# A change to a kernel

A Trainium2 kernel in Tile for eight cores. Each change is traced through the code before it is run; then its result is given, and at the end why.

## The inputs

From the reference program:

~~~python
kernel_name = 'mk_decoder_preln_d1_seqx_r8_3c0315'
~~~

The reference program's inputs, by name, type and shape, before any split over the cores:

~~~text
x: bfloat16 [8, 128, 512]
ctx_4096: bfloat16 [8, 128, 512]
L0_attn_W_in: bfloat16 [2048, 512]
L0_attn_conv_w: bfloat16 [1024, 4]
L0_attn_conv_b: bfloat16 [1024]
L0_attn_W_x: bfloat16 [64, 1024]
L0_attn_W_dt: bfloat16 [1024, 32]
L0_attn_b_dt: bfloat16 [1024]
L0_attn_A_log: bfloat16 [1024, 16]
L0_attn_D: bfloat16 [1024]
L0_attn_W_out: bfloat16 [512, 1024]
L0_xattn_Wq: bfloat16 [4096, 512]
L0_xattn_Wk: bfloat16 [1024, 512]
L0_xattn_Wv: bfloat16 [1024, 512]
L0_xattn_Wd: bfloat16 [512, 4096]
L0_ffn_A_w: bfloat16 [512, 512]
L0_ffn_B_w: bfloat16 [512, 512]
L0_ffn_Wq_w: bfloat16 [16, 512]
L0_ffn_keys: bfloat16 [64, 16]
~~~

## The kernel

This version passes the check below.

~~~python
from concourse import mybir
import concourse.bass as bass
from concourse.libnrt import PhysicalAddress, get_dma_mask_from_physical, logical_to_physical_core_id
from concourse.masks import make_identity
AF = mybir.ActivationFunctionType
ALU = mybir.AluOpType
AX = mybir.AxisListType
BF = mybir.dt.bfloat16
F32 = mybir.dt.float32
PSUM = bass.MemoryType.PSUM
NEG = -1.0e30
GM = 3
SC_ = 128.0 ** -0.5
T = 128
CORES = ("core_a", "core_b", "hbm")
def input_shard_spec():
    return {"x": (CORES, None, None), "ctx_4096": (CORES, None, None)}
def kernel(tc, ins, outs):
    nc = tc.nc
    with tc.tile_pool(name="const", bufs=1) as cp, tc.tile_pool(name="accp", bufs=1, space=PSUM) as accp:
        _body(tc, nc, ins, outs, cp, accp)
def pairs(ap, n):
    return ap.unsqueeze(2).to_broadcast([128, n, 64, 2])
def _body(tc, nc, ins, outs, cp, accp):
    V, S, G, PE = nc.vector, nc.scalar, nc.gpsimd, nc.tensor
    SY = nc.sync
    p1_pool = tc.tile_pool(name="phase1", bufs=1)
    p1 = p1_pool.__enter__()
    ET = mybir.EngineType
    sched = tc.manual_schedule(engines={ET.PE, ET.Activation, ET.DVE, ET.Pool})
    sched.__enter__()
    x_in = cp.tile([T, 512], BF, name="x_in")
    SY.dma_start(x_in[:], ins["x"][0])
    w_in = p1.tile([128, 4, 2048], BF, name="w_in")
    def load_win(j):
        SY.dma_start_transpose(w_in[:, :, j * 512:(j + 1) * 512], ins["L0_attn_W_in"][j * 512:(j + 1) * 512, :])
    cb8 = p1.tile([8, 128], BF, name="cb8")
    S.dma_start(cb8[:], ins["L0_attn_conv_b"].rearrange("(b p) -> b p", p=128))
    cw8 = p1.tile([8, 128, 4], BF, name="cw8")
    S.dma_start(cw8[:], ins["L0_attn_conv_w"].rearrange("(b p) k -> b p k", p=128))
    wdt = p1.tile([128, 8, 32], BF, name="wdt")
    S.dma_start(wdt[:], ins["L0_attn_W_dt"].rearrange("(p j) r -> p j r", j=8))
    load_win(0)
    load_win(1)
    al = p1.tile([128, 8, 16], BF, name="al")
    SY.dma_start(al[:], ins["L0_attn_A_log"].rearrange("(b p) n -> p b n", p=128))
    wx = p1.tile([128, 8, 64], BF, name="wx")
    SY.dma_start_transpose(wx[:], ins["L0_attn_W_x"][:, :])
    load_win(2)
    wdtT = p1.tile([33, 1024], BF, name="wdtT")
    SY.dma_start(wdtT[32:33, :], ins["L0_attn_b_dt"].rearrange("(o c) -> o c", o=1))
    dsk8 = p1.tile([8, 128], BF, name="dsk8")
    SY.dma_start(dsk8[:], ins["L0_attn_D"].rearrange("(b p) -> b p", p=128))
    load_win(3)
    wr_q = cp.tile([16, 512], BF, name="wr_q")
    keys = cp.tile([64, 16], BF, name="keys")
    ctxT = cp.tile([128, 4, T], BF, name="ctxT")
    SY.dma_start_transpose(ctxT[:], ins["ctx_4096"][0])
    wk = cp.tile([128, 4, 1024], BF, name="wk")
    SY.dma_start_transpose(wk[:], ins["L0_xattn_Wk"][:, :])
    wout = p1.tile([128, 8, 512], BF, name="wout")
    SY.dma_start_transpose(wout[:], ins["L0_attn_W_out"][:, :])
    SY.dma_start(wr_q[:], ins["L0_ffn_Wq_w"][:, :])
    SY.dma_start(keys[:], ins["L0_ffn_keys"][:, :])
    wv = cp.tile([128, 4, 1024], BF, name="wv")
    SY.dma_start_transpose(wv[:], ins["L0_xattn_Wv"][:, :])
    wqn = p1.tile([128, 4 * GM, 512], BF, name="wqn")
    SY.dma_start(wqn[:], ins["L0_xattn_Wq"][0:GM * 512, :].rearrange("(h p) d -> p h d", p=128))
    wq = cp.tile([128, 4, 4096 - GM * 512], BF, name="wq")
    nq = (4096 - GM * 512) // 2
    for i in range(2):
        SY.dma_start_transpose(wq[:, :, i * nq:(i + 1) * nq], ins["L0_xattn_Wq"][GM * 512 + i * nq:GM * 512 + (i + 1) * nq, :])
    wd = cp.tile([128, 32, 512], BF, name="wd")
    for i in range(2):
        SY.dma_start_transpose(wd[:, i * 16:(i + 1) * 16, :], ins["L0_xattn_Wd"][:, i * 2048:(i + 1) * 2048])
    aw = cp.tile([128, 4, 512], BF, name="aw")
    SY.dma_start_transpose(aw[:], ins["L0_ffn_A_w"][:, :])
    bw = cp.tile([128, 4, 512], BF, name="bw")
    SY.dma_start_transpose(bw[:], ins["L0_ffn_B_w"][:, :])
    ident = cp.tile([128, 128], BF, name="ident")
    make_identity(nc, ident[:])
    ident_b = ident[:].rearrange("p (l t) -> p l t", t=2).unsqueeze(1)
    mask = cp.tile([128, 128], BF, name="mask")
    G.memset(mask[:], 0.0)
    G.affine_select(out=mask[:], in_=mask[:], compare_op=ALU.is_ge, fill=NEG, base=0,
                    pattern=[[-1, 128]], channel_multiplier=1)
    oneh = p1.tile([8, 8, 128], BF, name="oneh")
    G.memset(oneh[:], 1.0)
    G.affine_select(out=oneh[:], in_=oneh[:], compare_op=ALU.is_equal, fill=0.0, base=0,
                    pattern=[[-1, 8], [0, 128]], channel_multiplier=1)
    wz = cp.tile([128, 512], BF, name="wz")
    V.memset(wz[:], 0.0)
    nhalf = cp.tile([128, 4], F32, name="nhalf")
    V.memset(nhalf[:], -0.5)
    onesr = cp.tile([1, 128], BF, name="onesr")
    V.memset(onesr[:], 1.0)
    xpad = p1.tile([128, 8, T + 3], BF, name="xpad")
    V.memset(xpad[:, :, 0:3], 0.0)
    tsT = cp.tile([33, T], BF, name="tsT")
    V.memset(tsT[32:33, :], 1.0)
    epsr = cp.tile([1, 1], BF, name="epsr")
    V.memset(epsr[:], (32 * 1e-6) ** 0.5)
    dA = []
    for i in range(6):
        t = p1.tile([128, 4, T], F32, name=f"dA{i}")
        V.memset(t[:, :, 0:1], 0.0)
        dA.append(t)
    def layernorm_T(srcs, dstT, psA, psB, tag, gain=1.0, scaled=True):
        st = cp.tile([T, 12], F32, name=f"st_{tag}")
        mv = cp.tile([T, 2], F32, name=f"mv_{tag}")
        ve = cp.tile([T, 1], F32, name=f"ve_{tag}")
        rs = cp.tile([T, 1], F32, name=f"rs_{tag}")
        nb = cp.tile([T, 1], F32, name=f"nb_{tag}")
        xa = cp.tile([T, 256], BF, name=f"xa_{tag}")
        xb = cp.tile([T, 256], BF, name=f"xb_{tag}")
        V.bn_stats(st[:, 0:6], srcs[0])
        V.bn_stats(st[:, 6:12], srcs[1])
        V.bn_aggr(mv[:], st[:])
        if scaled:
            V.tensor_scalar(ve[:], mv[:, 1:2], 1e-5, None, op0=ALU.add)
            G.tensor_tensor(rs[:], ve[:], nhalf[:, 0:1], op=ALU.pow)
            V.scalar_tensor_tensor(nb[:], mv[:, 0:1], -1.0, rs[:], op0=ALU.mult, op1=ALU.mult)
            S.activation(xb[:], srcs[1], AF.Identity, bias=nb[:], scale=rs[:])
            V.tensor_scalar(xa[:], srcs[0], mv[:, 0:1], rs[:], op0=ALU.subtract, op1=ALU.mult)
        else:
            V.tensor_scalar(nb[:], mv[:, 0:1], -1.0, None, op0=ALU.mult)
            S.activation(xb[:], srcs[1], AF.Identity, bias=nb[:])
            V.tensor_scalar(xa[:], srcs[0], mv[:, 0:1], None, op0=ALU.subtract)
            V.tensor_scalar(ve[:], mv[:, 1:2], 1e-5, None, op0=ALU.add)
            G.tensor_tensor(rs[:], ve[:], nhalf[:, 0:1], op=ALU.pow)
        for x_, ps in ((xa, psA), (xb, psB)):
            for k in range(2):
                PE.transpose(ps[:, k, :], x_[:, k * 128:(k + 1) * 128], ident[:])
        V.tensor_scalar(dstT[:, 0:2, :], psA[:], gain, None, op0=ALU.mult)
        S.mul(dstT[:, 2:4, :], psB[:], gain)
        return rs
    def warm(ps, n):
        for _ in range(n):
            PE.matmul(ps, wz[:, 0:128], wz[:], start=True, stop=True)
    u = p1.tile([128, 8, T], BF, name="u")
    sg = p1.tile([128, 8, T], BF, name="sg")
    uT = p1.tile([T, 8, 128], BF, name="uT")
    xnT = p1.tile([128, 4, T], BF, name="xnT")
    dB = p1.tile([T, 16, T], BF, name="dB")
    Cbc = p1.tile([128, 16, T], BF, name="Cbc")
    negA = cp.tile([128, 8, 16], F32, name="negA")
    diag_cw = p1.tile([128, 32, 128], BF, name="diag_cw")
    diag_D = p1.tile([128, 8, 128], BF, name="diag_D")
    KT = cp.tile([128, 8, T], BF, name="KT")
    VV = cp.tile([T, 8, 128], BF, name="VV")
    QK = cp.tile([128, GM, 4, 4, T], BF, name="QK")
    wrT = cp.tile([128, 4, 64], BF, name="wrT")
    th = p1.tile([128, 4, T], BF, name="th")
    dtu = p1.tile([128, 8, T], BF, name="dtu")
    bankA = accp.tile([T, 512], F32, name="bankA")
    bankB = accp.tile([T, 512], F32, name="bankB")
    acc = [bankA[:, 0:256], bankB[:, 0:256]]
    def acc_mm(lhsT, rhs, start=False, stop=False):
        for j in range(2):
            PE.matmul(acc[j], lhsT, rhs[:, j * 256:(j + 1) * 256], start=start, stop=stop, skip_group_check=True)
    dt_pool = tc.tile_pool(name="dtp", bufs=1, space=PSUM)
    dtp = dt_pool.__enter__()
    dtPs = [dtp.tile([128, 4, T], F32, name=f"dtP{j}") for j in range(2)]
    wp_pool = tc.tile_pool(name="wp", bufs=3, space=PSUM)
    wpp = wp_pool.__enter__()
    pp = ptp = wpp
    if True:
        warm(bankA[:], 8)
        for h in range(2):
            PE.matmul(dtPs[h][:], cb8[:], oneh[:, h * 4:(h + 1) * 4, :], start=True, stop=False, skip_group_check=True)
        trA = ptp.tile([128, 2, T], BF, name="trA", tag="w")
        trB = ptp.tile([128, 2, T], BF, name="trB", tag="w")
        layernorm_T([x_in[:, 0:256], x_in[:, 256:512]], xnT, trA, trB, "a")
        prs = []
        def proj(h):
            pr = pp.tile([128, 4, T], F32, name="pr", tag="w")
            for b in range(4):
                for k in range(4):
                    c = (h * 4 + b) * 128
                    PE.matmul(pr[:, b, :], w_in[:, k, c:c + 128], xnT[:, k, :], start=(k == 0), stop=(k == 3))
            prs.append(pr)
        cst = ptp.tile([128, 4, 8], BF, name="cst", tag="w")
        for k in range(4):
            PE.transpose(cst[:, k, :], cw8[:, :, k], ident[0:8, 0:8])
        cw2 = p1.tile([128, 8, 4, 2], BF, name="cw2")
        V.tensor_copy(cw2[:], cst[:].rearrange("p k b -> p b k").unsqueeze(3).to_broadcast([128, 8, 4, 2]))
        cw2f = cw2[:].rearrange("p b k t -> p (b k) t")
        proj(0)
        def diag_build(h):
            V.tensor_tensor(diag_cw[:, h * 16:(h + 1) * 16, :].rearrange("p n (l t) -> p n l t", t=2),
                            ident_b.to_broadcast([128, 16, 64, 2]), pairs(cw2f[:, h * 16:(h + 1) * 16, :], 16), op=ALU.mult)
        diag_build(0)
        S.copy(xpad[:, 0:4, 3:], prs[0][:])
        trw = ptp.tile([32, 8, 128], BF, name="trw", tag="w")
        for j in range(8):
            PE.transpose(trw[:, j, :], wdt[:, j, :], ident[:])
        proj(1)
        diag_build(1)
        V.tensor_copy(xpad[:, 4:8, 3:], prs[1][:])
        G.tensor_scalar(negA[:], al[:], 80.0, None, op0=ALU.min)
        S.activation(negA[:], negA[:], AF.Exp)
        S.preload_act_table(AF.Silu)
        G.tensor_scalar(negA[:], negA[:], -1.0, None, op0=ALU.mult)
        V.tensor_copy(wdtT[0:32, :].rearrange("r (p j) -> r j p", j=8), trw[:])
        for h in range(2):
            pc = dtPs[h]
            for b in range(4):
                bb = h * 4 + b
                for j in range(4):
                    PE.matmul(pc[:, b, :], diag_cw[:, bb * 4 + j, :], xpad[:, bb, j:j + T], start=False,
                              stop=(b == 3 and j == 3), skip_group_check=True)
            S.activation(u[:, h * 4:(h + 1) * 4, :], pc[:], AF.Silu)
        pgs = []
        def gate(h, lo=0, hi=4):
            if lo == 0:
                pgs.append(dtPs[0] if h else pp.tile([128, 4, T], F32, name="pg", tag="w"))
            pg = pgs[h]
            for b in range(lo, hi):
                for k in range(4):
                    c = 1024 + (h * 4 + b) * 128
                    PE.matmul(pg[:, b, :], w_in[:, k, c:c + 128], xnT[:, k, :], start=(k == 0), stop=(k == 3))
        gate(0, 0, 2)
        sp = ptp.tile([T, 33], F32, name="sp", tag="w")
        PE.matmul(sp[:, 32:33], onesr[:], epsr[:], start=True, stop=True)
        for b in range(8):
            PE.matmul(sp[:, 0:32], u[:, b, :], wx[:, b, 0:32], start=(b == 0), stop=(b == 7))
        s4 = cp.tile([T, 4], F32, name="s4")
        r4 = cp.tile([T, 4], F32, name="r4")
        sq = cp.tile([T, 40], BF, name="sq")
        S.activation(sq[:, 0:33], sp[:, 0:33], AF.Square, scale=32.0 ** -0.5, accum_out=s4[:, 0:1])
        G.tensor_tensor(r4[:, 0:1], s4[:, 0:1], nhalf[:, 0:1], op=ALU.pow)
        sbc = ptp.tile([T, 32], F32, name="sbc", tag="w")
        for b in range(8):
            PE.matmul(sbc[:], u[:, b, :], wx[:, b, 32:64], start=(b == 0), stop=(b == 7))
        S.activation(sq[:, 0:16], sbc[:, 0:16], AF.Square, scale=0.25, accum_out=s4[:, 1:2])
        S.activation(sq[:, 16:32], sbc[:, 16:32], AF.Square, scale=0.25, accum_out=s4[:, 2:3])
        gate(0, 2, 4)
        S.activation(sg[:, 0:4, :], pgs[0][:], AF.Silu)
        V.tensor_scalar(s4[:, 1:3], s4[:, 1:3], 1e-6, None, op0=ALU.add)
        G.tensor_tensor(r4[:, 1:3], s4[:, 1:3], nhalf[:, 1:3], op=ALU.pow)
        tsn = cp.tile([T, 32], BF, name="tsn")
        V.tensor_scalar(tsn[:], sp[:, 0:32], r4[:, 0:1], None, op0=ALU.mult)
        S.preload_act_table(AF.Softplus)
        warm(bankA[:], 2)
        trt = ptp.tile([32, T], BF, name="trt", tag="w")
        PE.transpose(trt[:], tsn[:], ident[:])
        warm(bankA[:], 1)
        V.tensor_copy(tsT[0:32, :], trt[:])
        for b in range(8):
            PE.matmul(dtPs[b // 4][:, b % 4, :], wdtT[:, b * 128:(b + 1) * 128], tsT[:], start=True, stop=True)
        Bn2 = cp.tile([T, 16, 2], BF, name="Bn2")
        V.tensor_scalar(Bn2[:], sbc[:, 0:16].unsqueeze(2).to_broadcast([T, 16, 2]), r4[:, 1:2], None, op0=ALU.mult)
        Cn = cp.tile([T, 16], BF, name="Cn")
        V.tensor_scalar(Cn[:], sbc[:, 16:32], r4[:, 2:3], None, op0=ALU.mult)
        for h in range(2):
            S.activation(dtPs[h][:], dtPs[h][:], AF.Softplus)
        S.preload_act_table(AF.Exp)
    def dbuild(h):
        (G if h else V).tensor_tensor(dB[:, h * 8:(h + 1) * 8, :].rearrange("p n (l t) -> p n l t", t=2),
                        ident_b.to_broadcast([128, 8, 64, 2]), pairs(Bn2[:, h * 8:(h + 1) * 8, :], 8), op=ALU.mult)
    pcbs = {}
    def cbc_mm(q):
        if q < 2:
            pcb = wpp.tile([128, 4, T], F32, name="pcb", tag="w")
        else:
            pcb = (bankA if q == 2 else bankB)[:].rearrange("p (n t) -> p n t", n=4)
        for n in range(4):
            PE.matmul(pcb[:, n, :], Cn[:, q * 4 + n:q * 4 + n + 1].to_broadcast([T, 128]), ident[:], start=True, stop=True)
        pcbs[q] = pcb[:] if q < 2 else pcb
    def cbc_evac(q):
        (V.tensor_copy if q < 2 else S.copy)(Cbc[:, q * 4:(q + 1) * 4, :], pcbs.pop(q))
    trus = {}
    def dtu_mul(h):
        V.tensor_tensor(dtu[:, h * 4:h * 4 + 4, :], dtPs[h][:], u[:, h * 4:h * 4 + 4, :], op=ALU.mult)
    def dtu_tr(h):
        tru = wpp.tile([128, 4, T], BF, name="tru", tag="w")
        for b in range(4):
            PE.transpose(tru[:, b, :], dtu[:, h * 4 + b, :], ident[:])
        trus[h] = tru
    def dtu_evac(h):
        (S.copy if h else V.tensor_copy)(uT[:, h * 4:h * 4 + 4, :], trus.pop(h)[:])
    with tc.tile_pool(name="yp", bufs=1, space=PSUM) as ypp, tc.tile_pool(name="hs", bufs=3) as hp:
        ybank = ypp.tile([128, 4, T], F32, name="ybank")
        ws, hhs, pds, ys = {}, {}, {}, {}
        def W(s):
            b, q = divmod(s, 4)
            w = wpp.tile([128, 4, T], F32, name="w", tag="w")
            for _ in range(1 if s < 2 or s in (16, 21, 23) or s >= 25 else 2):
                PE.matmul(w[:], uT[:, b, :], dB[:, q * 4:(q + 1) * 4, :], start=True, stop=True)
            ws[s] = w
        def E(s):
            b, q = divmod(s, 4)
            for n in range(4):
                S.activation(dA[s % 6][:, n, 1:], dtPs[b // 4][:, b % 4, 1:], AF.Exp, scale=negA[:, b, q * 4 + n:q * 4 + n + 1])
        def SC(s):
            if s % 2 == 0:
                hhs[s // 2] = hp.tile([128, 8, T], BF, name="hh")
                pds[s // 2] = hp.tile([128, 8, T], BF, name="pd")
            o = hhs[s // 2][:, (s % 2) * 4:(s % 2) * 4 + 4, :]
            V.tensor_tensor_scan(o.rearrange("p n l -> p (n l)"), dA[s % 6][:].rearrange("p n l -> p (n l)"),
                                 ws.pop(s)[:].rearrange("p n l -> p (n l)"), 0.0, ALU.mult, ALU.add)
        def PM(eng, h, lo, hi):
            c = (h % 2) * 8
            eng.tensor_tensor(pds[h][:, lo:hi, :], hhs[h][:, lo:hi, :], Cbc[:, c + lo:c + hi, :], op=ALU.mult)
        def Y(h):
            b = h // 2
            if h % 2 == 0:
                ys[b] = ybank[:, b % 4, :]
                PE.matmul(ys[b], diag_D[:, b, :], u[:, b, :], start=True, stop=False)
            for n in range(8):
                PE.matmul(ys[b], ident[:], pds[h][:, n, :], start=False, stop=(h % 2 == 1 and n == 7))
        def YG(b):
            yg = hp.tile([128, T], BF, name="yg")
            if b < 4:
                V.tensor_tensor(yg[:], ys.pop(b), sg[:, b, :], op=ALU.mult)
            else:
                V.scalar_tensor_tensor(yg[:], ys.pop(b), 0.5, sg[:, b, :], op0=ALU.mult, op1=ALU.mult)
            acc_mm(yg[:], wout[:, b, :], stop=(b == 7))
        kps = {}
        def kv_mm(j):
            kp = dtPs[0]
            if j < 2:
                for g in range(4):
                    for k in range(4):
                        c = (j * 4 + g) * 128
                        PE.matmul(kp[:, g, :], wk[:, k, c:c + 128], ctxT[:, k, :], start=(k == 0), stop=(k == 3))
            else:
                for k in range(4):
                    PE.matmul(kp[:], ctxT[:, k, :], wv[:, k, (j - 2) * 512:(j - 1) * 512], start=(k == 0), stop=(k == 3))
            kps[j] = kp
        def kv_evac(j):
            dst = KT if j < 2 else VV
            S.copy(dst[:, (j % 2) * 4:(j % 2) * 4 + 4, :], kps.pop(j)[:])
        mps = {}
        def qk_mm(m):
            mp = wpp.tile([128, 4, T], F32, name="mp", tag="w") if 7 <= m < 10 else dtPs[m % 2]
            for k in range(4):
                PE.matmul(mp[:, k, :], wqn[:, m, k * 128:(k + 1) * 128], KT[:, m // 4, :], start=True, stop=True)
            mps[m] = mp
        def qk_evac(m):
            S.mul(QK[:, m // 4, :, m % 4, :], mps.pop(m)[:], SC_)
        dbuild(0)
        dbuild(1)
        cbc_mm(0)
        cbc_mm(1)
        cbc_evac(0)
        dtu_mul(0)
        dtu_tr(0)
        cbc_mm(2)
        cbc_mm(3)
        cbc_evac(1)
        dtu_evac(0)
        W(0)
        dtu_mul(1)
        W(1)
        E(0)
        E(1)
        csd = wpp.tile([128, 8], BF, name="csd", tag="w")
        PE.transpose(csd[:], dsk8[:], ident[0:8, 0:8])
        dsk2 = cp.tile([128, 8, 2], BF, name="dsk2")
        E(2)
        E(3)
        mw = {27: (0,), 28: (1, 2), 29: (3, 4), 30: (5,), 31: (6,)}
        for s in range(32):
            if s + 2 < 32:
                W(s + 2)
            if s + 4 < 32:
                E(s + 4)
            SC(s)
            if s == 5:
                acc_mm(ident[:], x_in[:], start=True)
            if s == 0:
                V.tensor_copy(dsk2[:], csd[:].unsqueeze(2).to_broadcast([128, 8, 2]))
                G.tensor_tensor(diag_D[:].rearrange("p n (l t) -> p n l t", t=2), ident_b.to_broadcast([128, 8, 64, 2]),
                                pairs(dsk2[:], 8), op=ALU.mult)
                cbc_evac(2)
            if s == 1:
                cbc_evac(3)
            if s == 7:
                dtu_tr(1)
            if s == 9:
                dtu_evac(1)
            if s == 14:
                gate(1)
            if s == 16:
                S.activation(th[:], pgs[1][:], AF.Tanh, scale=0.5)
            if s == 18:
                V.scalar_tensor_tensor(sg[:, 4:8, :], th[:], 1.0, pgs[1][:], op0=ALU.add, op1=ALU.mult)
            if s in (19, 21, 23, 25):
                kv_mm((s - 19) // 2)
            if s in (20, 22, 24, 27):
                kv_evac((s - 20) // 2)
            if (s % 4 == 3 and 4 < s < 31) or s == 30:
                YG((s + 1) // 4 - 2 if s < 30 else 6)
            if s % 2 == 1:
                h = s // 2
                if h < 15:
                    PM(G, h, 0, 8)
                if h >= 1:
                    Y(h - 1)
            for m in mw.get(s, ()):
                qk_mm(m)
                qk_evac(m)
        PM(V, 15, 0, 4)
        PM(V, 15, 4, 8)
        Y(15)
        for m in (7, 8):
            qk_mm(m)
            qk_evac(m)
        YG(7)
        qk_mm(9)
        qk_evac(9)
        qk_mm(10)
        qk_mm(11)
    wp_pool.__exit__(None, None, None)
    p1_pool.__exit__(None, None, None)
    p2_pool = tc.tile_pool(name="phase2", bufs=1)
    p2 = p2_pool.__enter__()
    fin = [p2.tile([T, 256], BF, name=f"fin{j}") for j in range(2)]
    every = [p2.tile([T, 7, 256], BF, name=f"every{j}") for j in range(2)]
    x2T = p2.tile([128, 4, T], BF, name="x2T")
    with tc.tile_pool(name="s_p", bufs=2, space=PSUM) as spp, \
            tc.tile_pool(name="t_p", bufs=1, space=PSUM) as tpp, tc.tile_pool(name="o_p", bufs=1, space=PSUM) as oopp, \
            tc.tile_pool(name="as", bufs=3, reuse_waits="tile") as ap:
        wps = spp.tile([128, 4, T], F32, name="wps", tag="sp_")
        warm(wps[:].rearrange("p a b -> p (a b)"), 2)
        tr2a = tpp.tile([128, 2, T], BF, name="tr2a", tag="t")
        tr2b = oopp.tile([128, 2, T], BF, name="tr2b", tag="oP")
        rs2 = layernorm_T(acc, x2T, tr2a, tr2b, "b", scaled=False)
        nrs2 = p2.tile([T, 1], F32, name="nrs2")
        V.tensor_scalar(nrs2[:], rs2[:], -1.0, None, op0=ALU.mult)
        qk_evac(10)
        qk_evac(11)
        for j in range(2):
            G.memset(every[j][:].bitcast(F32), 0.0)
        cc_cm = tc.collective(replica_groups=[list(range(8))], shared_outs=[every[0][:], every[1][:]], sems=2)
        cc = cc_cm.__enter__()
        qps = {}
        qTs, sps, Ps, sms, Pns, pTs, oTs, nss, nms = {}, {}, {}, {}, {}, {}, {}, {}, {}
        def S1(g, lo=0, hi=4):
            qp = dtPs[(g + 1) % 2]
            for h in range(lo, hi):
                c = ((g - GM) * 4 + h) * 128
                for k in range(4):
                    PE.matmul(qp[:, h, :], wq[:, k, c:c + 128], x2T[:, k, :], start=(k == 0), stop=(k == 3))
            qps[g] = qp
        def QT(g):
            qTs[g] = ap.tile([128, 4, T], BF, name="qT", bufs=4)
            V.tensor_scalar(qTs[g][:], qps.pop(g)[:], SC_, None, op0=ALU.mult)
        def S2(g):
            sp_ = spp.tile([T, 4, T], F32, name="sp_", tag="sp_")
            if g < GM:
                for k in range(4):
                    PE.matmul(sp_[:].rearrange("p h k -> p (h k)"), x2T[:, k, :], QK[:, g, k].rearrange("p h k -> p (h k)"), start=(k == 0), stop=(k == 3))
                sps[g] = sp_
                return
            q = qTs.pop(g)
            for h in range(4):
                PE.matmul(sp_[:, h, :], q[:, h, :], KT[:, g, :], start=True, stop=True)
            sps[g] = sp_
        def SM(g):
            sp_ = sps.pop(g)
            nm = ap.tile([T, 4], F32, name="nm")
            ns = nss[g] = ap.tile([T, 4, T], F32, name="ns")
            nms[g] = nm
            for h in range(4):
                V.tensor_tensor_reduce(ns[:, h, :], sp_[:, h, :], mask[:], nrs2[:], 3.0e38, ALU.add, ALU.min, nm[:, h:h + 1])
        def SE(g, lo=0, hi=4):
            ns, nm = nss[g], nms[g]
            if lo == 0:
                Ps[g] = ap.tile([T, 4, T], BF, name="P")
                sms[g] = ap.tile([T, 4], F32, name="sm")
            for h in range(lo, hi):
                S.activation(Ps[g][:, h, :], ns[:, h, :], AF.Exp, bias=nm[:, h:h + 1], scale=-1.0, accum_out=sms[g][:, h:h + 1])
        def NR(g):
            rc = ap.tile([T, 4, 2], BF, name="rc")
            with nc.allow_low_precision("softmax weights are rounded to bf16"):
                V.reciprocal(rc[:], sms.pop(g)[:].unsqueeze(2).to_broadcast([T, 4, 2]))
            Pns[g] = ap.tile([T, 4, T], BF, name="Pn")
            (G if g in NRP else V).tensor_tensor(Pns[g][:].rearrange("p n (l t) -> p n l t", t=2), Ps.pop(g)[:].rearrange("p n (l t) -> p n l t", t=2),
                            pairs(rc[:], 4), op=ALU.mult)
        def S3(g):
            pTp = tpp.tile([128, 4, T], BF, name="pTp", tag="t")
            Pn = Pns.pop(g)
            for h in range(4):
                PE.transpose(pTp[:, h, :], Pn[:, h, :], ident[:])
            pTs[g] = ap.tile([128, 4, T], BF, name="pT")
            V.tensor_copy(pTs[g][:], pTp[:])
        def S4(g):
            oP = dtPs[g // 4] if g in (3, 5) else oopp.tile([128, 4, T], F32, name="oP", tag="oP")
            PE.matmul(oP[:], VV[:, g, :], pTs.pop(g)[:], start=True, stop=True)
            oTs[g] = ap.tile([128, 4, T], BF, name="oT", bufs=6)
            (V.tensor_copy if g in ODV else S.copy)(oTs[g][:], oP[:])
        def S5(g, lo=0, hi=4):
            oT = oTs[g]
            for j, h in [(j, h) for j in range(2) for h in range(lo, hi)] if g == 7 else [(j, h) for h in range(lo, hi) for j in range(2)]:
                PE.matmul(acc[j], oT[:, h, :], wd[:, g * 4 + h, j * 256:(j + 1) * 256], start=False,
                          stop=(g == 7 and h == 3), skip_group_check=True)
        rw = {}
        def router_w(j):
            if j == 0:
                rw["t"] = spp.tile([16, 64], BF, name="trk", tag="sp_")
                PE.transpose(rw["t"][:], keys[:], ident[0:64, 0:64])
            elif j == 1:
                rw["k"] = p2.tile([16, 64], BF, name="kT")
                S.copy(rw["k"][:], rw["t"][:])
            elif j == 2:
                rw["p"] = spp.tile([128, 4, 64], F32, name="pw", tag="sp_")
                for k in range(4):
                    PE.matmul(rw["p"][:, k, :], wr_q[:, k * 128:(k + 1) * 128], rw["k"][:], start=True, stop=True)
            else:
                S.mul(wrT[:], rw["p"][:], 0.5)
        ODV = (4,)
        NRP = (0, 1, 2)
        LSE = (3, 4)
        S2(0)
        S2(1)
        for i in range(8):
            if i >= 2:
                NR(i - 2)
            SM(i)
            if i not in LSE:
                SE(i)
            if 1 <= i < 6:
                QT(i + 2)
            if 1 <= i < 7:
                S2(i + 1)
            if i >= 5:
                S5(i - 5, 2, 4)
            if i >= 3:
                S4(i - 3)
            if i in LSE:
                SE(i)
            if i == 3:
                S1(6, 0, 2)
            if 4 <= i < 7:
                S5(i - 4, 0, 2)
            if i >= 2:
                S3(i - 2)
            if i + GM < 8:
                S1(i + GM, 2 * (i == 3))
        router_w(0)
        router_w(1)
        NR(6)
        S5(3)
        S5(4, 0, 2)
        S4(5)
        router_w(2)
        S3(6)
        NR(7)
        S5(4, 2, 4)
        S4(6)
        S5(5, 0, 2)
        S3(7)
        S5(5, 2, 4)
        S5(6, 0, 1)
        S4(7)
        S5(6, 1, 4)
        router_w(3)
        S5(7)
    dt_pool.__exit__(None, None, None)
    with tc.tile_pool(name="f_p", bufs=1, space=PSUM) as fp:
        x3T = p2.tile([128, 4, T], BF, name="x3T")
        tr3a = fp.tile([128, 2, T], BF, name="tr3a", tag="ta")
        tr3b = fp.tile([128, 2, T], BF, name="tr3b", tag="tb")
        zps = [fp.tile([T, 32, 8], F32, name=f"zp{j}") for j in range(2)]
        wps = fp.tile([T, 512], F32, name="wps", tag="wps")
        warm(wps[:], 5)
        rs3 = layernorm_T(acc, x3T, tr3a, tr3b, "c", gain=2.0, scaled=False)
        rp = fp.tile([T, 64], F32, name="rp", tag="rp")
        for k in range(4):
            PE.matmul(rp[:], x3T[:, k, :], wrT[:, k, :], start=(k == 0), stop=(k == 3))
        for j in range(2):
            for k in range(4):
                PE.matmul(zps[j][:].rearrange("p e r -> p (e r)"), x3T[:, k, :], aw[:, k, j * 256:(j + 1) * 256], start=(k == 0), stop=(k == 3))
        warm(wps[:], 3)
        m8 = p2.tile([T, 8], F32, name="m8")
        V.max(m8[:], rp[:])
        s1 = p2.tile([T, 64], F32, name="s1")
        V.match_replace(s1[:], m8[:], rp[:], -3.0e38)
        nmx = p2.tile([T, 1], F32, name="nmx")
        V.tensor_scalar(nmx[:], m8[:, 0:1], -1.0, rs3[:], op0=ALU.mult, op1=ALU.mult)
        ex = p2.tile([T, 64], F32, name="ex")
        S.activation(ex[:], rp[:], AF.Exp, bias=nmx[:], scale=rs3[:])
        zs = [p2.tile([T, 32, 8], BF, name=f"zs{j}") for j in range(2)]
        for j in range(2):
            S.activation(zs[j][:], zps[j][:], AF.Identity, scale=rs3[:])
        m8b = p2.tile([T, 8], F32, name="m8b")
        V.max(m8b[:], s1[:])
        s2 = p2.tile([T, 64], F32, name="s2")
        V.match_replace(s2[:], m8b[:], s1[:], -3.0e38)
        gt = p2.tile([T, 64, 2], BF, name="gt")
        den = p2.tile([T, 1], F32, name="den")
        V.scalar_tensor_tensor(gt[:], s2[:].unsqueeze(2).to_broadcast([T, 64, 2]), -3.0e38,
                               ex[:].unsqueeze(2).to_broadcast([T, 64, 2]), op0=ALU.is_le, op1=ALU.mult, accum_out=den[:])
        rd = p2.tile([T, 1], F32, name="rd")
        V.reciprocal(rd[:], den[:])
        diag_r = p2.tile([T, T], BF, name="diag_r")
        zg = p2.tile([T, 64, 8], BF, name="zg")
        zgf = zg[:].rearrange("p e r -> p (e r)")
        tr4s = [fp.tile([128, T], F32, name=f"tr4{j}", tag=t) for j, t in enumerate(("ta", "tb", "rp", "wps"))]
        zT = p2.tile([128, 4, T], BF, name="zT")
        for j in range(2):
            V.tensor_tensor(zg[:, j * 32:(j + 1) * 32, :].rearrange("p e (r t) -> p e r t", t=2),
                            zs[j][:].rearrange("p e (r t) -> p e r t", t=2),
                            gt[:, j * 32:(j + 1) * 32, :].unsqueeze(2).to_broadcast([T, 32, 4, 2]), op=ALU.mult)
            if j == 0:
                V.tensor_scalar(diag_r[:], ident[:], rd[:], 2.0, op0=ALU.mult, op1=ALU.mult)
            for k in range(2):
                c = (2 * j + k) * 128
                PE.matmul(tr4s[2 * j + k][:], zgf[:, c:c + 128], diag_r[:], start=True, stop=True)
        for k in range(4):
            (S.copy if k % 2 else V.tensor_copy)(zT[:, k, :], tr4s[k][:])
        for j in range(2):
            for k in range(4):
                PE.matmul(acc[j], zT[:, k, :], bw[:, k, j * 256:(j + 1) * 256], start=False, stop=(k == 3), skip_group_check=True)
            (S.copy if j == 0 else V.tensor_copy)(fin[j][:], acc[j])
    for arm in tc.SwitchCoreId([ET.Pool]):
        rank = arm.logical % 8
        root = logical_to_physical_core_id(arm.logical - rank, arm.node_id_4)
        to = PhysicalAddress.from_phys(root, node_id=arm.node_id_4)
        if rank:
            for j in range(2):
                cc.remote_dma(every[j][:, rank - 1, :], fin[j][:], remote_sem=cc.sems[j], pid=to.pnc, routing_id=to.rid,
                              dma_engine_mask=get_dma_mask_from_physical(arm.pa.phys, root))
        else:
            cc.wait_entry_barrier(synchronizes=[every[0][:], every[1][:]])
            n = sum(bin(get_dma_mask_from_physical(logical_to_physical_core_id(arm.logical + r, arm.node_id_4), root)).count("1")
                    for r in range(1, 8))
            for j in range(2):
                cc.wait_inc(cc.sems[j], n, acquire=[every[j][:]])
    cc_cm.__exit__(None, None, None)
    sched.__exit__(None, None, None)
    for j in range(2):
        SY.dma_start(out=outs[0][0, :, j * 256:(j + 1) * 256], in_=fin[j][:])
    for j in range(2):
        SY.dma_start(out=outs[0][1:8, :, j * 256:(j + 1) * 256].rearrange("r p f -> p r f"), in_=every[j][:])
    p2_pool.__exit__(None, None, None)
~~~

## The check

Each version is built for the chip and then run in the instruction-level simulator with its race detector on. The run must end, and the outputs must be finite and agree with the reference within bounds. A version can fail by a data race, a semaphore race, a deadlock, NaN or inf, wrong values, a read of memory that it has not written, or a refusal by the build. The simulator fills memory that was never written with NaN and refuses most reads of bytes that still belong to an earlier tile. Tile gives a tile its slot at its first write; tiles of one tag take their slots in the order in which the code first writes them, while other ready work may be reordered; a deadlock over slots is found when the kernel is built. The race detector takes semaphore waits and drains, with what follows from them, as order. Queue order serves between TensorE's matmuls and transposes, except in the row-tile case below; on another engine it does not order a compute instruction's write after an earlier compute instruction's read, whatever the distance. It also counts as data races, when nothing orders them, two engines on one PSUM bank and 32-partition quadrant, reads included; two matmuls from different row tiles of one tiling mode into one bank and quadrant; and two Pool instructions in which different Q7 cores both read or both write the same 16 partitions, the cores being counted from each operand's start partition. A wait on an engine's compute instruction covers its earlier compute instructions. Most reads of SBUF or PSUM bytes last written under another tensor's name are refused, padding included.

## Change 1, to the kernel above

~~~diff
--- before.py
+++ after.py
@@ -333,7 +333,7 @@
             S.copy(dst[:, (j % 2) * 4:(j % 2) * 4 + 4, :], kps.pop(j)[:])
         mps = {}
         def qk_mm(m):
-            mp = wpp.tile([128, 4, T], F32, name="mp", tag="w") if 7 <= m < 10 else dtPs[m % 2]
+            mp = wpp.tile([128, 4, T], F32, name="mp", tag="w") if 7 <= m < 9 else dtPs[m % 2]
             for k in range(4):
                 PE.matmul(mp[:, k, :], wqn[:, m, k * 128:(k + 1) * 128], KT[:, m // 4, :], start=True, stop=True)
             mps[m] = mp
@@ -360,7 +360,7 @@
         dsk2 = cp.tile([128, 8, 2], BF, name="dsk2")
         E(2)
         E(3)
-        mw = {27: (0,), 28: (1, 2), 29: (3, 4), 30: (5,), 31: (6,)}
+        mw = {27: (0,), 28: (1, 2), 29: (3, 4), 30: (5,)}
         for s in range(32):
             if s + 2 < 32:
                 W(s + 2)
@@ -404,14 +404,14 @@
         PM(V, 15, 0, 4)
         PM(V, 15, 4, 8)
         Y(15)
-        for m in (7, 8):
+        for m in (6, 7):
             qk_mm(m)
             qk_evac(m)
         YG(7)
+        qk_mm(8)
+        qk_evac(8)
         qk_mm(9)
-        qk_evac(9)
         qk_mm(10)
-        qk_mm(11)
     wp_pool.__exit__(None, None, None)
     p1_pool.__exit__(None, None, None)
     p2_pool = tc.tile_pool(name="phase2", bufs=1)
@@ -429,8 +429,8 @@
         rs2 = layernorm_T(acc, x2T, tr2a, tr2b, "b", scaled=False)
         nrs2 = p2.tile([T, 1], F32, name="nrs2")
         V.tensor_scalar(nrs2[:], rs2[:], -1.0, None, op0=ALU.mult)
+        qk_evac(9)
         qk_evac(10)
-        qk_evac(11)
         for j in range(2):
             G.memset(every[j][:].bitcast(F32), 0.0)
         cc_cm = tc.collective(replica_groups=[list(range(8))], shared_outs=[every[0][:], every[1][:]], sems=2)
@@ -514,6 +514,8 @@
         NRP = (0, 1, 2)
         LSE = (3, 4)
         S2(0)
+        qk_mm(11)
+        qk_evac(11)
         S2(1)
         for i in range(8):
             if i >= 2:
~~~

### Trace

1. The hunks in order.
 - `qk_mm`: `7 <= m < 10` becomes `7 <= m < 9`, so m=9 moves from tag "w" to `dtPs[1]`.
 - `mw`: key 31 goes, so m=6 leaves the scan loop.
 - Tail: (7, 8) becomes (6, 7); then `YG(7)`, m=8 with its evacuation, and the matmuls of 9 and 10. `qk_mm(11)` leaves.
 - After the second layer norm: evacuations 9, 10 instead of 10, 11.
 - Group loop prologue: `qk_mm(11)` and `qk_evac(11)` stand between `S2(0)` and `S2(1)`.

2. PSUM homes. m=6 goes to `dtPs[0]`, 7 and 8 to "w" slots, 9 to `dtPs[1]`, 10 to `dtPs[0]`, 11 to `dtPs[1]`. Is a bank overwritten before its read? m=5 on `dtPs[1]` is evacuated at s=30, long before 9. m=6 on `dtPs[0]` is evacuated before `qk_mm(10)`. m=9 is evacuated by `qk_evac(9)`, written before `qk_mm(11)`. Tile tracks these write-after-read pairs, so semaphores order them.

3. Tag "w" has three slots. The old tail used three tiles, the new one two, each read by its evacuation. Nothing new holds a slot.

4. `dtPs` next serves `S1`: g=3 uses `dtPs[0]` at i=0 after `qk_evac(10)`, and g=4 uses `dtPs[1]` at i=1 after `qk_evac(11)`. `E(31)`, the last reader of softplus output in `dtPs[1]`, is written at s=27, before m=1 at s=28. These close.

5. Is QK complete before use? `qk_evac(11)` writes `QK[:, 2, :, 3, :]`. `S2(0)` reads `QK[:, 0, k]`, `S2(1)` reads `QK[:, 1, k]`, and the first trip with `1 <= i < 7`, i=1, calls `S2(2)`, which reads `QK[:, 2, k]`. The write precedes it in the text. Every m from 0 to 11 is written once. Values are right if the operands survive.

6. Operands of the moved matmul: `wqn[:, m, k * 128:(k + 1) * 128]` and `KT[:, m // 4, :]`. `KT` comes from `cp`, which stays open. `wqn = p1.tile([128, 4 * GM, 512], BF, name="wqn")` comes from `phase1`. `p1_pool.__exit__(None, None, None)` now stands before `qk_mm(11)`; formerly every `wqn` read stood before that line. So row 11 of `wqn` is read after its pool has been given up.

7. What takes that space? `phase2` opens next: `fin` 2 x 512 bytes per partition, `every` 2 x 3584, `x2T` 1024, then pool `as` on top. `phase1` holds about 29952 bytes before `wqn` in textual order (16384 + 256 + 1024 + 512 + 256 + 1024 + 2048 + 256 + 8192), and `wqn` takes 12288. The first `phase2` tiles alone are near 9 KiB, so by that layout they need not touch `wqn`; `as`, about 25 KiB more, could. Actual addresses are not printed.

8. What holds `phase2` back? A tile's release depends on all its accessors, so the release of `wqn` depends on `qk_mm(11)`. The kernel passes `reuse_waits="tile"` for `as` only, which suggests that reuse waits elsewhere are coarser than one tile. Under such a wait, the first write of `x2T`, `V.tensor_scalar(dstT[:, 0:2, :], ...)`, waits for all of `phase1`, hence for `qk_mm(11)`.

9. Does `qk_mm(11)` wait for `x2T`? `tc.manual_schedule` includes PE, so PE keeps the written order. `S2(0)` comes first and reads `x2T[:, k, :]`. The chain is: `x2T` write, `S2(0)`, `qk_mm(11)`, release of `wqn`, `x2T` write. That is a cycle. `every`, memset by G, and `nrs2` meet the same wait.

10. Alternatives to the cycle. If the release is fixed at the exit, `qk_mm(11)` reads a tile whose bytes may belong to `as` or `phase2`: a stale read, or a refusal. If waits go by overlapping bytes alone, `x2T` might clear `wqn`; then `SM(0)` on V could wait for `qk_mm(11)` without a cycle, since PE needs nothing from `SM(0)` before it. That last course would pass.

11. Weighing: banks, tags and QK coverage close. The decisive fault is a `phase1` operand used after that pool's exit, behind a PE reader of a tile in the successor pool. The forecast is a cycle over space found at build, with a stale read next; how finely `phase2` waits is not printed, which leaves some chance of a pass.

Verdict before the run: it deadlocks (chance of passing: 14 in 100).

### Result

The version deadlocked.

~~~text
concourse.bass_interp.DeadlockException: Deadlock detected!
Core 0, ins I-1041, BassTilePoolBoundary (release boundary of pool phase1) from kernel.py::416 deadlocked waiting for instruction I-1102, InstMatmult from kernel.py::338 to complete in instruction I-1041
Core 0, ins I-1041, BassTilePoolBoundary (release boundary of pool phase1) from kernel.py::416 deadlocked waiting for instruction I-1104, InstMatmult from kernel.py::338 to complete in instruction I-1041
Core 0, ins I-1041, BassTilePoolBoundary (release boundary of pool phase1) from kernel.py::416 deadlocked waiting for instruction I-2738, BassTileRelease from test.py::544 to start in instruction I-1041
Core 0, ins I-1042, BassTilePoolBoundary (alloc boundary of pool phase2) from kernel.py::418 deadlocked waiting for instruction I-1041, BassTilePoolBoundary (release boundary of pool phase1) from kernel.py::416 to complete in instruction I-1042
Core 0, ins I-1059, BassTilePoolBoundary (alloc boundary of pool as) from kernel.py::424 deadlocked waiting for instruction I-1041, BassTilePoolBoundary (release boundary of pool phase1) from kernel.py::416 to start in instruction I-1059
Core 0, ins I-1086, InstTensorScalarPtr from kernel.py::134 deadlocked waiting for instruction I-1042, BassTilePoolBoundary (alloc boundary of pool phase2) from kernel.py::418 to complete in 
~~~

## Trying a fix

Steps 6, 8 and 9 found this cycle. `phase1`'s release boundary I-1041 waits for matmuls I-1102 and I-1104 of `qk_mm`; `phase2`'s alloc boundary I-1042 waits for I-1041, and I-1086, an InstTensorScalarPtr, for I-1042. The repair lets `wqn` outlive `phase1`, keeping the moved matmul.

~~~diff
--- before.py
+++ after.py
@@ -65,5 +65,5 @@
     wv = cp.tile([128, 4, 1024], BF, name="wv")
     SY.dma_start_transpose(wv[:], ins["L0_xattn_Wv"][:, :])
-    wqn = p1.tile([128, 4 * GM, 512], BF, name="wqn")
+    wqn = cp.tile([128, 4 * GM, 512], BF, name="wqn")
     SY.dma_start(wqn[:], ins["L0_xattn_Wq"][0:GM * 512, :].rearrange("(h p) d -> p h d", p=128))
     wq = cp.tile([128, 4, 4096 - GM * 512], BF, name="wq")
~~~

With `wqn` in `cp`, `phase1` has no reader after its exit, so its release no longer waits for `qk_mm(11)`. The peak before that exit keeps its sum, about 205000 bytes per partition with `hs`; later, 12288 more bytes give about 157000, both below 208 KiB. `dtPs[1]` passes from m=9 to 11 to `S1(4)`, each after an evacuation. A small risk remains of a fault hidden by the build failure. Chance of passing: 90 in 100.

The patched version passed the check.

The run confirms that taking `wqn` from `cp` removes the cycle at build and that no further fault of the check lay behind it; the patched version was not run on a chip. The patch cures the fault and keeps every line of the change. It gives up the 12288 bytes per partition that `wqn` formerly returned when `phase1` closed. The space totals of the forecast were recounted from the code, not printed by the run.

## Why change 1 failed

The deciding rule comes from the message: a pool that follows in the space and, like `phase2`, is opened without `reuse_waits="tile"` waits for the earlier pool's release boundary, and that boundary waits for the earlier pool's accessors. In the kernel before the change every `qk_mm` stood before `p1_pool.__exit__(None, None, None)` and before `S2(0)`, so the release needed nothing from an instruction queued behind a reader of a `phase2` tile.

On a chip. The build stops while the instructions are being ordered, so no program exists and nothing reaches a chip.

The trace in hindsight. The forecast of the trace was right. Steps 6 and 9 decide and hold: the late read of `wqn`, and the circle through `x2T` and PE order. Recounted: 29952 bytes before `wqn`, 12288 for it, 9216 for the first `phase2` tiles; all agree.

Step 8 inferred a coarse wait from `reuse_waits="tile"`; the message confirms it with a boundary for the whole pool. That settles step 10: neither the stale read nor the wait by overlapping bytes is the course taken, and the space count of step 7 does not decide. The alloc boundary of `as` is listed too, but as waiting for I-1041 to start, where that of `phase2` waits for it to complete.

Step 9 names one route back to `x2T`; the code has a second, since `qk_mm(11)` rewrites `dtPs[1]` after `qk_evac(9)`, which stands on the scalar engine behind `S.mul(dstT[:, 2:4, :], psB[:], gain)`, another write of `x2T`. The patched version keeps both orders and passes, because neither leads to the release of `phase1` any longer. That PE keeps written order rests on the name `manual_schedule`, though the reported deadlock fits it.

To carry over. When a read of a pool's tile is moved past that pool's exit, check whether it comes, by the written order of an engine or by a wait on another instruction, after an instruction that needs a tile of the pool opened next in that space.
